# A change to a kernel

A Trainium2 kernel in raw Bass. Each change is traced through the code before it is run; then its result is given, and at the end why.

## The inputs

From the reference program:

~~~python
kernel_name = 'mk_sandwich_d1_jaxref_r4_19b08c'
~~~

The reference program's inputs, by name, type and shape:

~~~text
L0_attn_x: float32 [1, 2048, 512]
L0_attn_Wq: float32 [512, 512]
L0_attn_Wk: float32 [512, 512]
L0_attn_Wv: float32 [512, 512]
L0_attn_Wo: float32 [512, 512]
L0_attn_Wbeta: float32 [512, 16]
L0_attn_ln_w: float32 [16, 32]
L0_attn_ln_b: float32 [16, 32]
L0_attn_Wg1: float32 [512, 32]
L0_attn_Wg2: float32 [32, 512]
L0_attn_norm_w: float32 [512]
L0_ffn_gate_w: float32 [512, 1536]
L0_ffn_up_w: float32 [512, 1536]
L0_ffn_down_w: float32 [1536, 512]
L0_ffn_gate_scale: float32 [1536]
L0_ffn_up_scale: float32 [1536]
L0_ffn_down_scale: float32 [512]
~~~

## The kernel

This version passes the check below. Parts that the changes do not touch are left out, as marked.

~~~python
from contextlib import ExitStack
import numpy as np
import concourse.bass as bass
from concourse import mybir
F32 = mybir.dt.float32
F32R = mybir.dt.float32r
I32 = mybir.dt.int32
ALU = mybir.AluOpType
ACT = mybir.ActivationFunctionType
AX_X = mybir.AxisListType.X
P = 128
T, D = 2048, 512
H, DH = 16, 32
CH = 16
DG = 32
I = 1536
NT = T // P
NC = P // CH
KD = D // P
MI = I // P
RM = 2
NR = MI // RM
PAIR = 2 * P
# ... lines 24 to 29 stand in the diff
C_CHM = C_TRI + 64
C_ROW = C_CHM + 64
# ... lines 32 to 39 stand in the diff
        self.sem, self.names, self.next = sem, names.split(), 0
    def one(self, name):
        assert self.names[self.next] == name, (name, self.names[self.next])
        self.next = (self.next + 1) % len(self.names)
        return self.sem, 1
    def at(self, name, n):
        return len(self.names) * n + self.names.index(name) + 1
def begun(n):
    return not isinstance(n, int) or n >= 0
def build(nc, x, wq, wk, wv, wo, wbeta, wg1, wg2, norm_w, ln_w, ln_b, gate_w, up_w, down_w,
          gate_s, up_s, down_s, ln_wf, ln_bf, consts, out):
    ctx = ExitStack()
    with ctx:
        def sb(name, cols, dt=F32, rows=P):
            return ctx.enter_context(nc.sbuf_tensor(name, [rows, cols], dt))
        def sem(name):
            return ctx.enter_context(nc.semaphore(name))
# ... lines 57 to 60 left out
        nw, gs, us = sb("nw", KD), sb("gs", MI), sb("us", MI)
        ds = sb("ds", D)
        bR = sb("bR", 64)
        wF, bF, wbF = sb("wF", 4), sb("bF", 4), sb("wbF", 4)
        wK, w2K = sb("wK", 64), sb("w2K", 64)
        cst = sb("cst", NCONST)
        ident = cst[:, C_ID:C_ID + P]
        xt, xnT = sb("xt", D), sb("xnT", D)
        xn = dv = rT = sb("xn_dv_rT", D)
        qtok = kn = thT = sb("q_kn_th", D)
# ... lines 71 to 100 stand in the diff
        st["y"] = sb("st_y", 6)
        mv = {n: sb(f"mv_{n}", 2) for n in "pafy"}
        ve = {n: sb(f"ve_{n}", 1) for n in "pafy"}
# ... lines 104 to 106 left out
        kss, rk = sb("kss", H), sb("rk", H)
        qss, rq = sb("qss", H), sb("rq", H)
        oss, ro = sb("oss", H), sb("ro", H)
        pause = sb("pause", 1)
# ... lines 111 to 119 stand in the diff
        s_wk, s_wv, s_wq, s_wo = sem("s_wk"), sem("s_wv"), sem("s_wq"), sem("s_wo")
        s_stage = [sem(f"s_stage{n}") for n in range(len(wst))]
        s_magic, s_shift, s_quant = sem("s_magic"), sem("s_shift"), sem("s_quant")
        s_mask = sem("s_mask")
        s_zero = sem("s_zero")
        s_setup = sem("s_setup")
        s_x, s_out = sem("s_x"), sem("s_out")
        s_xr = [sem(f"s_xr{s}") for s in range(2)]
# ... lines 128 to 147 stand in the diff
        tail_g = Steps(sem("tail_g"), "ra nba rf nbf")
        pair_t = Steps(sem("pair_t"), "xT0 xT1")
        pair_a = Steps(sem("pair_a"), "xh x1h")
        pair_v = Steps(sem("pair_v"), "xl")
        ffn_t = Steps(sem("ffn_t"), "g u")
# ... lines 153 to 159 stand in the diff
        x_t = x.rearrange("(t p) d -> t p d", p=P)
        out_t = out.rearrange("(t p) d -> t p d", p=P)
        def rows(t):
            return t[:, :].rearrange("p (m e) -> p m e", e=DH)
        def heads(t):
            return t[:, :].rearrange("p (h e) -> p h e", e=DH)
        def wide(t, n=DH):
            return t.unsqueeze(2).broadcast_to([t.shape[0], t.shape[1], n])
        def feat(t):
            return t[:, :].rearrange("p (lo m c) -> p m lo c", lo=2, c=CH)
        def bdk(s):
            return BDk[s][:, :].rearrange("p (m gp r) -> p m gp r", gp=2, r=64)
# ... lines 172 to 178 stand in the diff
            for t in range(FILL):
# ... lines 180 to 189 left out
        def rounds(t, s, h):
# ... lines 191 to 199 stand in the diff
        UNITS = 3 * MI
        def units(t, j):
            c = NC * t + j if isinstance(t, int) else -1
            return [u for u in range(c * 3 // 2, (c + 1) * 3 // 2) if u < UNITS] if c >= 0 else []
        def last_units(t, j):
            return units(t, j - 1) if j else units(t - 1, NC - 1) if isinstance(t, int) and t else []
        block = ctx.enter_context(nc.Block())
        @block.sync
        def _(sp):
            def stage(u):
                src = (gate_w, up_w, down_w)[u % 3]
# ... lines 211 to 231 left out
            def body(t, s, h):
                norm, prep, scan, post, tail = live(t)
# ... lines 234 to 252 left out
        def _(pe):
            mm = nc.tensor.matmul
# ... lines 255 to 258 left out
            def turn(dst, src, one):
                for g in range(4):
                    ins = nc.tensor.transpose(dst[:, g * P:(g + 1) * P], src[:, g * P:(g + 1) * P], ident)
                ins.then_inc(*one)
# ... lines 263 to 274 left out
                    pe.wait_ge(prep_v.sem, prep_v.at("em", t - 1))
# ... lines 276 to 294 left out
                pe.wait_ge(prep_a.sem, prep_a.at("qT", t))
                turn(PA[1], qtok, prep_t.one("qT2"))
            def prep_vv(t):
                pe.wait_ge(prep_v.sem, prep_v.at("qR", t))
# ... lines 299 to 307 left out
                pe.wait_ge(prep_v.sem, prep_v.at("kR", t))
# ... lines 309 to 311 left out
            def prep_cen(t):
                pe.wait_ge(prep_a.sem, prep_a.at("rT", t))
                mm(PA[0][:, :], cst[:, C_CEN:C_CEN + P], rT[:, :], start=True, stop=True).then_inc(*prep_t.one("cen"))
            def prep_brow(t):
                pe.wait_ge(prep_v.sem, prep_v.at("rR", t))
                mm(PA[0][:, 0:P], cst[:, C_REP:C_REP + P], bx[:, :], start=True, stop=True).then_inc(*prep_t.one("brow"))
            def read_state(n, j, s):
# ... lines 319 to 322 left out
                if begun(c - 1):
# ... lines 324 to 330 stand in the diff
                    pe.wait_ge(diag_a.sem, diag_a.at(f"q{j // 4}", n))
                if begun(c - 1):
                    pe.wait_ge(scan_a.sem, scan_a.at("qh", c - 1))
                for gh in range(2):
                    for gp in range(2):
# ... lines 336 to 353 stand in the diff
                pe.wait_ge(post_v.sem, post_v.at("ogT", n))
# ... lines 355 to 403 left out
            def body(t, s, h):
                norm, prep, scan, post, tail = live(t)
                o = 1 - s
                ffn = rounds(t, s, h)
                for j in range(NC):
# ... lines 409 to 438 left out
                            ffn_u(*ffn[2])
# ... lines 440 to 446 stand in the diff
                        if s and is_pair(h - 1):
                            pair_xT(h - 1)
                    if j == 3 and prep:
# ... lines 450 to 482 left out
        def _(act):
            fn = nc.scalar.activation
# ... lines 485 to 494 left out
                    act.wait_ge(prep_v.sem, prep_v.at("thR", t - 1))
# ... lines 496 to 502 left out
                    act.wait_ge(prep_v.sem, prep_v.at("bx", t - 1))
# ... lines 504 to 507 left out
                    act.wait_ge(prep_v.sem, prep_v.at("rR", t - 1))
# ... lines 509 to 514 left out
            def prep_BDk(t, s):
                act.wait_ge(prep_t.sem, prep_t.at("kT1", t))
                if begun(NC * (t - 1) - 1):
                    act.wait_ge(scan_t.sem, scan_t.at("kh", NC * (t - 1) - 1))
                for h in range(4):
                    q = slice(32 * h, 32 * h + 32)
# ... lines 521 to 526 stand in the diff
                    ins = fn(rT[:, m * P:(m + 1) * P], PA[0][:, m * P:(m + 1) * P], ACT.Identity,
                             scale=wF[:, m:m + 1], bias=wbF[:, m:m + 1])
                ins.then_inc(*prep_a.one("rT"))
            def prep_th(t):
                act.wait_ge(prep_t.sem, prep_t.at("gate", t))
                fn(thT[:, :], PA[1][:, :], ACT.Tanh, scale=0.5).then_inc(*prep_a.one("th"))
            def diag_q(n, half, s):
                act.wait_ge(prep_a.sem, prep_a.at("qT", n))
                if begun(NC * (n - 1) + 4 * half + 3):
                    act.wait_ge(scan_t.sem, scan_t.at("qs", NC * (n - 1) + 4 * half + 3))
                for h in range(4):
                    q = slice(32 * h, 32 * h + 32)
                    ins = fn(bdq[q, half, :, :, own(h)],
                             qT[s][q, :].rearrange("p (g f j c) -> p f g j c", g=4, f=2, j=4)[:, half], ACT.Copy)
                ins.then_inc(*diag_a.one(f"q{half}"))
# ... lines 542 to 548 stand in the diff
                act.wait_ge(scan_t.sem, scan_t.at("qa", NC * n + j))
                if j == 0:
                    if begun(n - 2):
                        act.wait_ge(post_v.sem, post_v.at("n", n - 2))
                fn(chunk_cols(qhR[s], j), QH[:, 0:64].rearrange("p (gh e) -> p gh e", gh=2), ACT.Copy)\
                    .then_inc(*scan_a.one("qh"))
            def post_qsq(n, s):
                act.wait_ge(scan_a.sem, scan_a.at("qh", NC * n + NC - 1))
# ... lines 557 to 560 left out
                act.wait_ge(post_v.sem, post_v.at("og", n))
# ... lines 562 to 591 left out
            def pair_x1h(p):
# ... lines 593 to 595 left out
                for k in range(2):
                    ins = fn(x1h[k][:, :], x1[k][:, :], ACT.Copy)
                ins.then_inc(*pair_a.one("x1h"))
# ... lines 599 to 607 stand in the diff
                ins.then_inc(*ffn_a.one("silu"))
            def ffn_fh(p, r):
                c = NR * p + r
# ... lines 611 to 614 left out
            def body(t, s, h):
                norm, prep, scan, post, tail = live(t)
# ... lines 617 to 619 left out
                for j in range(NC):
                    if scan and (prep or j + 1 < NC):
                        act.wait_ge(scan_t.sem, scan_t.at("kh", NC * t + j))
                        if j + 1 < NC:
                            chunk_q(t, j + 1, s)
# ... lines 625 to 630 stand in the diff
# ... lines 631 to 635 left out
                    if j == 1:
                        if tail:
                            tail_xf(t - 2, s, h - 1)
                        if prep:
                            prep_q(t + 1)
# ... lines 641 to 646 stand in the diff
                            prep_ksq(t + 1)
                    if j == 3:
                        if prep:
# ... lines 650 to 652 left out
# ... lines 653 to 658 stand in the diff
                            post_osq(t - 1)
                        if prep:
                            diag_q(t + 1, 0, o)
                    if j == 5:
                        if prep:
                            prep_BDk(t + 1, o)
                        if 2 in ffn:
# ... lines 666 to 671 stand in the diff
# ... lines 672 to 684 left out
            def prologue():
# ... lines 686 to 692 left out
# ... lines 693 to 698 stand in the diff
# ... lines 699 to 701 left out
# ... lines 702 to 776 stand in the diff
# ... lines 777 to 779 left out
            def fin_ry(n):
                pool.wait_ge(fin_v.sem, fin_v.at("yve", n))
# ... lines 782 to 818 stand in the diff
                        if fin:
                            fin_ry(2 * (h - 2) + 1)
                        if norm:
# ... lines 822 to 832 stand in the diff
                pool.wait_ge(s_const, 16)
                norm_rs(0)
# ... lines 835 to 842 stand in the diff
            tt, ts, stt = nc.vector.tensor_tensor, nc.vector.tensor_scalar, nc.vector.scalar_tensor_tensor
            red = nc.vector.tensor_reduce
            def add_eps(dst, src, eps, one):
                ts(dst, src, eps, None, ALU.add).then_inc(*one)
            def norm_stats(src, k, steps, names, n):
                a, b, c, d = names
                nc.vector.bn_stats(st[k][:, :], src).then_inc(*steps.one(a))
                dve.wait_ge(steps.sem, steps.at(a, n))
                nc.vector.memset(pause[:, :], 0.0)
                nc.vector.bn_aggr(mv[k][:, :], st[k][:, :]).then_inc(*steps.one(b))
                dve.wait_ge(steps.sem, steps.at(b, n))
                ts(nm[k][:, :], mv[k][:, 0:1], -1.0, None, ALU.mult).then_inc(*steps.one(c))
# ... lines 855 to 858 left out
# ... lines 859 to 866 stand in the diff
                    dve.wait_ge(prep_t.sem, prep_t.at("brow", t - 1))
                for gh in range(2):
                    e = bt[:, :].rearrange("p (gp gh h) -> p gh gp h", gp=2, gh=2)[:, gh]
# ... lines 870 to 872 left out
                ins.then_inc(*prep_v.one("bx"))
            def turn(dst, src, one):
                nc.vector.transpose(rows(dst), feat(src)).then_inc(*one)
# ... lines 876 to 882 stand in the diff
                dve.wait_ge(prep_t.sem, prep_t.at("qT2", t))
                tt(heads(kn), heads(PA[0]), wide(rk[:, :]), ALU.mult).then_inc(*prep_v.one("kn"))
            def prep_d(t):
                dve.wait_ge(prep_v.sem, prep_v.at("kn", t))
                dve.wait_ge(prep_t.sem, prep_t.at("v", t))
# ... lines 888 to 897 stand in the diff
            def prep_eta(t, s):
                dve.wait_ge(prep_t.sem, prep_t.at("brow", t))
                tt(em.rearrange("p (m h) -> p m h", h=8), PA[0][:, 0:P].rearrange("p (m h) -> p m h", h=8),
                   cst[:, C_ROW:C_ROW + 8].unsqueeze(1).broadcast_to([P, 16, 8]), ALU.mult).then_inc(*prep_v.one("em"))
                dve.wait_ge(prep_v.sem, prep_v.at("em", t))
                red(etaR[:, s * 16:(s + 1) * 16], em.rearrange("p (m h) -> p m h", h=8), AX_X, ALU.add)\
                    .then_inc(*prep_v.one("er"))
                dve.wait_ge(prep_v.sem, prep_v.at("er", t))
                tt(etaM[:, s * 32:(s + 1) * 32].rearrange("p (m gp) -> p m gp", gp=2),
                   wide(etaR[:, s * 16:(s + 1) * 16], 2),
                   cst[:, C_GPM:C_GPM + 2].unsqueeze(1).broadcast_to([P, 16, 2]), ALU.mult).then_inc(*prep_v.one("eM"))
            def g2(t, w=DH):
                return t.rearrange("p (gh e) -> p gh e", e=w)
# ... lines 911 to 953 stand in the diff
                tt(S, S, dS.rearrange("p (g e) -> p g e", e=DH), ALU.add).then_inc(*scan_v.one("S"))
# ... lines 955 to 974 stand in the diff
            def post_ogT(n):
                dve.wait_ge(post_v.sem, post_v.at("on", n))
                nc.vector.transpose(feat(ogT), rows(o2)).then_inc(*post_v.one("ogT"))
# ... lines 978 to 1001 left out
            def ffn_fl(p, r):
                dve.wait_ge(ffn_a.sem, ffn_a.at("fh", NR * p + r))
                tt(fl[:, :], f[:, :], fh[:, :].bitcast(F32), ALU.subtract).then_inc(*low_v.one("fl"))
# ... lines 1005 to 1016 left out
            def magic(u):
# ... lines 1018 to 1020 left out
                m = wmg[u % 2]
                ts(m[:, :].bitcast(I32), wst[u % 3][:, :].bitcast(I32), 0x7F800000, 0x00400000,
# ... lines 1023 to 1028 stand in the diff
                    .then_inc(s_quant, 1)
            def body(t, s, h):
                norm, prep, scan, post, tail = live(t)
# ... lines 1032 to 1034 left out
                for j in range(NC):
                    if scan:
                        scan_front(t, j, s)
                        scan_back(t, j, s)
                    if j == 0 and post:
# ... lines 1040 to 1045 stand in the diff
                        ffn_f(*ffn[1])
                    if j == 4 and prep:
# ... lines 1048 to 1060 left out
                    if j == 0:
                        if tail:
                            tail_x1(t - 2, s)
                        if 0 in ffn:
# ... lines 1065 to 1070 stand in the diff
                        if fin:
                            fin_stats(2 * (h - 2))
# ... lines 1073 to 1078 stand in the diff
                            fin_out(2 * (h - 2), 0)
                            fin_y(2 * (h - 2) + 1, 1, h - 2)
                        if post:
                            post_og(t - 1, o)
                    if j == 4:
                        if prep:
                            prep_d(t + 1)
                        if post:
# ... lines 1087 to 1091 left out
                            x_stats(t + 2)
# ... lines 1093 to 1098 stand in the diff
                            fin_out(2 * (h - 2) + 1, 1)
                    if j == 7:
                        if prep:
                            prep_eta(t + 1, o)
# ... lines 1103 to 1119 stand in the diff
                prep_qR(0, 0)
                prep_kn(0)
# ... lines 1122 to 1127 stand in the diff
                dve.wait_ge(s_wo, 16)
# ... lines 1129 to 1131 left out
                ins.then_inc(s_setup, 1)
                dve.wait_ge(s_setup, 4)
                dve.wait_ge(s_mask, 2)
            timeline(body, prologue, dve)
def _consts():
    tok = np.arange(P)
    c, gp, h4 = tok % CH, tok // 64, tok // CH % 4
    table = np.zeros((P, NCONST), np.float32)
# ... lines 1140 to 1144 left out
    table[:, C_ROW:C_ROW + 8] = (gp[:, None] == col[None, :] // 4) & (h4[:, None] == col[None, :] % 4)
# ... lines 1146 to 1153 stand in the diff
    a = a.reshape(2, 2, 4, DH).transpose(0, 2, 1, 3)[:, :, None]
    return np.broadcast_to(a, (2, 4, CH, 2, DH)).reshape(P, 2 * DH)
# ... lines 1156 to 1168 left out
    ins = {
        "x": A["L0_attn_x"].reshape(T, D), "wq": columns(A["L0_attn_Wq"]),
        "wk": columns(A["L0_attn_Wk"]), "wv": columns(A["L0_attn_Wv"]),
        "wo": _by_feature(A["L0_attn_Wo"]).reshape(D, D), "wbeta": A["L0_attn_Wbeta"], "wg1": A["L0_attn_Wg1"], "wg2": columns(A["L0_attn_Wg2"]),
        "norm_w": _by_feature(A["L0_attn_norm_w"]).T, "ln_w": _by_row(A["L0_attn_ln_w"]),
        "ln_b": _by_row(A["L0_attn_ln_b"]), "gate_w": blocks(A["L0_ffn_gate_w"], I),
# ... lines 1175 to 1189 left out
~~~

## The check

Each version is built for the chip and then run in the instruction-level simulator with its race detector on. The run must end, and the outputs must be finite and agree with the reference within bounds. A version can fail by a data race, a semaphore race, a deadlock, NaN or inf, wrong values, a read of memory that it has not written, or a refusal by the build. The simulator fills memory that was never written with NaN and refuses most reads of bytes that still belong to an earlier tile. The race detector takes semaphore waits and drains, with what follows from them, as order. Queue order serves between TensorE's matmuls and transposes, except in the row-tile case below; on another engine it does not order a compute instruction's write after an earlier compute instruction's read, whatever the distance. It also counts as data races, when nothing orders them, two engines on one PSUM bank and 32-partition quadrant, reads included; two matmuls from different row tiles of one tiling mode into one bank and quadrant; and two Pool instructions in which different Q7 cores both read or both write the same 16 partitions, the cores being counted from each operand's start partition. A wait on an engine's compute instruction covers its earlier compute instructions. Most reads of SBUF or PSUM bytes last written under another tensor's name are refused, padding included.

## Change 1, to the kernel above

~~~diff
--- before.py
+++ after.py
@@ -24,6 +24,7 @@
 KAPPA = float(DH) ** 0.5
 EPS_LN = 1e-5
 EPS = 1e-6
+PAD = (DH * EPS / 2) ** 0.5
 C_ID = 0
 C_REP = C_ID + P
 C_TRI = C_REP + P
@@ -32,8 +33,9 @@
 C_GPM = C_ROW + 8
 C_HM = C_GPM + 2
 C_NH = C_HM + 4
-C_ONE = C_NH + 16
-C_CEN = C_ONE + 16
+C_ONE = C_NH + 1
+C_EPS = C_ONE + 1
+C_CEN = C_EPS + 3
 NCONST = C_CEN + P
 class Steps:
     def __init__(self, sem, names):
@@ -71,30 +73,30 @@
         g1T = sb("g1T", P, rows=DG)
         bt, bx = sb("bt", H), sb("bx", P)
         etaR, etaM = sb("etaR", 2 * 16), sb("etaM", 2 * 32)
-        qT, qR, rR, kR, thR = ([sb(f"{n}{s}", D) for s in range(2)] for n in ("qT", "qR", "rR", "kR", "thR"))
+        qT, qR, thR = ([sb(f"{n}{s}", D) for s in range(2)] for n in ("qT", "qR", "thR"))
+        rR, kR = sb("rR", D), sb("kR", D)
         BDk = [sb(f"BDk{s}", 2 * NC * 2 * 64) for s in range(2)]
         BDq = sb("BDq", 2 * NC * 2 * 64)
-        BDkR, ATB = sb("BDkR", 2 * P), sb("ATB", P)
+        BDkR = sb("BDkR", NC * P)
+        ATB = sb("ATB", P)
         SQ = sb("SQ", 4 * 48)
         SQv = SQ[:, :].rearrange("p (g e) -> p g e", g=4)
-        S = SQv[:, :, 0:DH]
-        ka, ysq = sb("ka", 2 * 48), sb("ysq", 2 * 33)
-        kav = ka[:, :].rearrange("p (gh e) -> p gh e", gh=2)
-        y, kq = kav[:, :, 0:DH], kav[:, :, DH:48]
-        PR, sums, u = sb("PR", 3 * 64), sb("sums", 8), sb("u", 64)
-        yy = sb("yy", 2 * 64)
-        em = PR[:, 0:P]
-        VX, VE = sb("VX", P), sb("VE", 64)
-        wR = VE
-        ss, rho, re, rec = sb("ss", 2), sb("rho", 2), sb("re", 4), sb("rec", 2)
+        S = SQv[:, :, CH:48]
+        work = sb("work", 5 * 64)
+        Pw, u, g, gy, t_ = (work[:, 64 * n:64 * (n + 1)] for n in range(5))
+        em = work[:, 0:P]
+        mP, dot = sb("mP", 2), sb("dot", 2)
+        VX = sb("VX", P)
+        wR = VX[:, 0:64]
+        sy, rho, rho2, re = sb("sy", 6), sb("rho", 2), sb("rho2", 2), sb("re", 4)
         qhR = [sb(f"qhR{s}", D) for s in range(2)]
         x1 = [sb(f"x1{s}", D) for s in range(2)]
         x1h = [sb(f"x1h{s}", D) for s in range(2)]
         o1, o2 = sb("o1", D), sb("o2", D)
         ogT = o1
         xh, xl = sb("xh", KD * PAIR, F32R), sb("xl", KD * PAIR, F32R)
+        fh, fl = sb("fh", D, F32R), sb("fl", D, F32R)
         f = sb("f", D)
-        fh, fl = sb("fh", D, F32R), sb("fl", D, F32R)
         yb = sb("yb", D)
         xn2 = [sb(f"xn2{s}", D) for s in range(2)]
         st = {n: sb(f"st_{n}", 6) for n in "paf"}
@@ -111,9 +113,9 @@
         wst = [x1h[0], x1h[1], xn2[1]]
         wmg = [yb, f]
         bank = [ctx.enter_context(nc.psum_tensor(f"bank{n}", [P, 512], F32)) for n in range(8)]
-        KA, dS = bank[0][:, 0:96], bank[0][:, 128:256]
+        KA, dS = bank[0][:, 0:100], bank[0][:, 128:256]
         KAv = KA.rearrange("p (gh e) -> p gh e", gh=2)
-        KH = KAv[:, :, 0:DH]
+        kq, KH, pads = KAv[:, :, 0:CH], KAv[:, :, CH:48], KAv[:, :, 48:50]
         QH = bank[1]
         PA, G, U4, Y = bank[2:4], bank[4], bank[5], bank[6:8]
         s_const, s_small = sem("s_const"), sem("s_small")
@@ -128,20 +130,20 @@
         norm_v = Steps(sem("norm_v"), "stats mv nm veps")
         norm_g = Steps(sem("norm_g"), "rs nb")
         norm_a = Steps(sem("norm_a"), "xn")
-        prep_v = Steps(sem("prep_v"), "kss kse qR kn d kR bx rR thR em er eM")
+        prep_v = Steps(sem("prep_v"), "kss qR kn d kR bx qb rR thR em er eM")
         prep_a = Steps(sem("prep_a"), "xnT q ksq qT BDk g1 beta rT th")
         prep_t = Steps(sem("prep_t"), "xnT q k qT1 qT2 v kT2 kT1 g1 beta dT gate cen brow")
-        prep_g = Steps(sem("prep_g"), "rk b1 qb")
+        prep_g = Steps(sem("prep_g"), "kse rk b1")
         diag_a = Steps(sem("diag_a"), "q0 q1")
+        kdiag_a = Steps(sem("kdiag_a"), "k0 k1 k2 k3")
         chunk_a = Steps(sem("chunk_a"), "q")
-        chunk_g = Steps(sem("chunk_g"), "kR at")
         scan_t = Steps(sem("scan_t"), "kh qs upd qa")
-        scan_v = Steps(sem("scan_v"), "y p ysq ry ss py sums u yy h0 h1 g0 g1 t0 t1 vx ve S")
-        scan_g = Steps(sem("scan_g"), "rho rec re")
+        scan_v = Steps(sem("scan_v"), "bn p m at u g0 g1 s0 s1 t0 t1 vx S")
+        scan_g = Steps(sem("scan_g"), "rho rho2 re")
         scan_a = Steps(sem("scan_a"), "qh")
-        post_v = Steps(sem("post_v"), "qss qse n og oss ose on ogT")
+        post_v = Steps(sem("post_v"), "qss n nw o og oss on ogT")
         post_a = Steps(sem("post_a"), "qsq osq")
-        post_g = Steps(sem("post_g"), "rq nw o ro")
+        post_g = Steps(sem("post_g"), "qse rq ose ro")
         tail_t = Steps(sem("tail_t"), "wo")
         tail_v = Steps(sem("tail_v"), "as aa anm ave x1 fs fa fnm fve")
         tail_a = Steps(sem("tail_a"), "xc xf")
@@ -153,7 +155,7 @@
         down_t = Steps(sem("down_t"), "dn")
         ffn_a = Steps(sem("ffn_a"), "silu fh")
         ffn_v = Steps(sem("ffn_v"), "f")
-        low_v, low_g = Steps(sem("low_v"), "fl"), Steps(sem("low_g"), "fl")
+        low_v = Steps(sem("low_v"), "fl")
         fin_v = Steps(sem("fin_v"), "y ys ya ynm yve out")
         fin_g = Steps(sem("fin_g"), "ry nby")
         fin_a = Steps(sem("fin_a"), "yc")
@@ -172,7 +174,7 @@
         bdq = BDq[:, :].rearrange("p (f g j r) -> p f g j r", f=2, g=4, j=4)
         def chunk_cols(t, j):
             return t[:, :].rearrange("p (gh j e) -> p gh j e", gh=2, e=DH)[:, :, j, :]
-        bdkr = BDkR[:, :].rearrange("p (gh r) -> p gh r", gh=2)
+        bdkr = BDkR[:, :].rearrange("p (gh j r) -> p gh j r", gh=2, r=P)
         FILL, DRAIN = 4, 4
         def timeline(body, prologue, eng):
             prologue()
@@ -191,9 +193,7 @@
             plan = [(h - 2, 5), (h - 1, 0), (h - 1, 1)] if s else [(h - 2, 2), (h - 2, 3), (h - 2, 4)]
             return {n: p for n, p in enumerate(plan) if is_pair(p[0])}
         def low(p, r):
-            if r % 3 == 2:
-                return low_v.sem, low_v.at("fl", 2 * p + r // 3)
-            return low_g.sem, low_g.at("fl", 4 * p + (r // 3 * 2 + r % 3))
+            return low_v.sem, low_v.at("fl", NR * p + r)
         def is_pair(p):
             return not isinstance(p, int) or 0 <= p < NT // 2
         atb = ATB[:, :].rearrange("p (gh r) -> p gh r", gh=2)
@@ -324,7 +324,7 @@
                     pe.wait_ge(scan_v.sem, scan_v.at("S", c - 1))
                 for gh in range(2):
                     for gp in range(2):
-                        ins = mm(KAv[gp * 64:(gp + 1) * 64, gh, :], bdk(s)[:, gh * NC + j, gp, :],
+                        ins = mm(KAv[gp * 64:(gp + 1) * 64, gh, 0:48], bdk(s)[:, gh * NC + j, gp, :],
                                  SQv[:, 2 * gh + gp, :], start=True, stop=True, skip_group_check=True)
                 ins.then_inc(*scan_t.one("kh"))
                 if j % 4 == 0:
@@ -336,18 +336,20 @@
                         ins = mm(QH[gp * 64:(gp + 1) * 64, gh * DH:(gh + 1) * DH], bdq[:, j // 4, 2 * gp + gh, j % 4, :],
                                  S[:, 2 * gh + gp, :], start=(gh == 0), stop=False, skip_group_check=True)
                 ins.then_inc(*scan_t.one("qs"))
-            def write_state(n, j):
+            def write_state(n, j, s):
                 c = NC * n + j
-                pe.wait_ge(chunk_g.sem, chunk_g.at("at", c))
+                if j % 2 == 0:
+                    pe.wait_ge(kdiag_a.sem, kdiag_a.at(f"k{j // 2}", n))
                 pe.wait_ge(scan_v.sem, scan_v.at("vx", c))
-                mm(dS[:, 0:64], bdkr[:, 0, :], VX[:, 0:64], start=True, stop=True)
-                pe.wait_ge(scan_v.sem, scan_v.at("ve", c))
-                ins = mm(dS[:, 64:128], bdkr[:, 1, :], VX[:, 64:128], start=True, stop=True)
+                for gh in range(2):
+                    e = slice(gh * 64, (gh + 1) * 64)
+                    ins = mm(dS[:, e], bdkr[:, gh, j % 4, :], VX[:, e], start=True, stop=True)
                 ins.then_inc(*scan_t.one("upd"))
                 for gh in range(2):
                     for gp in range(2):
                         p = slice(gp * 64, (gp + 1) * 64)
-                        ins = mm(QH[p, gh * DH:(gh + 1) * DH], atb[p, gh, :], VE[p, gh * DH:(gh + 1) * DH],
+                        v = slice((2 * gh + gp) * DH, (2 * gh + gp + 1) * DH)
+                        ins = mm(QH[p, gh * DH:(gh + 1) * DH], atb[p, gh, :], VX[p, v],
                                  start=False, stop=True, skip_group_check=True)
                 ins.then_inc(*scan_t.one("qa"))
             def post_wo(n):
@@ -440,7 +442,7 @@
                     if j == 7 and post:
                         post_wo(t - 1)
                     if scan:
-                        write_state(t, j)
+                        write_state(t, j, s)
                     if j == 1:
                         if 0 in ffn:
                             ffn_down(*ffn[0])
@@ -521,6 +523,18 @@
                     ins = fn(bdk(s)[q, :, :, own(h)].rearrange("p m gp c -> p gp m c"),
                              PA[0][q, :].rearrange("p (gp m c) -> p gp m c", gp=2, c=CH), ACT.Copy)
                 ins.then_inc(*prep_a.one("BDk"))
+            def diag_k(t, two):
+                act.wait_ge(prep_v.sem, prep_v.at("kR", t))
+                last = NC * t + 2 * two - 3
+                if begun(last):
+                    act.wait_ge(scan_t.sem, scan_t.at("upd", last))
+                place = slice(two % 2 * 2, two % 2 * 2 + 2)
+                js = slice(2 * two, 2 * two + 2)
+                for h in range(4):
+                    ins = fn(bdkr[:, :, place, h * DH:(h + 1) * DH],
+                             kR[:, :].rearrange("p (gh j e) -> p gh j e", gh=2, e=DH)[:, :, js], ACT.Identity,
+                             scale=cst[:, C_HM + h:C_HM + h + 1])
+                ins.then_inc(*kdiag_a.one(f"k{two}"))
             def prep_rT(t):
                 act.wait_ge(prep_t.sem, prep_t.at("dT", t))
                 for m in range(4):
@@ -542,7 +556,7 @@
             def chunk_q(n, j, s):
                 if j == 0:
                     act.wait_ge(prep_a.sem, prep_a.at("qT", n))
-                fn(SQ[:, :].rearrange("p (gh gp e) -> p gh gp e", gh=2, gp=2)[:, :, :, DH:48],
+                fn(SQ[:, :].rearrange("p (gh gp e) -> p gh gp e", gh=2, gp=2)[:, :, :, 0:CH],
                    qT[s][:, :].rearrange("p (gp gh j c) -> p j gh gp c", gp=2, gh=2, c=CH)[:, j], ACT.Copy)\
                     .then_inc(*chunk_a.one("q"))
             def take_qh(n, j, s):
@@ -599,9 +613,8 @@
             def ffn_silu(p, r):
                 c = NR * p + r
                 act.wait_ge(ffn_t.sem, ffn_t.at("g", c))
-                last = (p, r - 1) if r else (p - 1, NR - 1)
-                if begun(last[0]):
-                    act.wait_ge(*low(*last))
+                if begun(c - 1):
+                    act.wait_ge(low_v.sem, low_v.at("fl", c - 1))
                 for q in range(RM):
                     ins = fn(f[:, q * PAIR:(q + 1) * PAIR], G[:, q * PAIR:(q + 1) * PAIR], ACT.Silu,
                              scale=gs[:, RM * r + q:RM * r + q + 1])
@@ -625,6 +638,8 @@
                         else:
                             chunk_q(t + 1, 0, o)
                     if j == 0:
+                        if scan:
+                            diag_k(t, 1)
                         if prep:
                             prep_xnT(t + 1)
                         if post:
@@ -641,6 +656,8 @@
                         if scan:
                             diag_q(t, 1, s)
                     if j == 2:
+                        if scan:
+                            diag_k(t, 2)
                         if s and is_pair(h - 1):
                             pair_xh(h - 1)
                         if prep:
@@ -653,6 +670,8 @@
                         if fin:
                             fin_yc(2 * (h - 2), 0)
                     if j == 4:
+                        if scan:
+                            diag_k(t, 3)
                         if 1 in ffn:
                             ffn_fh(*ffn[1])
                         if post:
@@ -666,6 +685,7 @@
                             ffn_silu(*ffn[2])
                     if j == 6:
                         if prep:
+                            diag_k(t + 1, 0)
                             prep_rT(t + 1)
                             prep_th(t + 1)
                         if fin:
@@ -693,6 +713,8 @@
                 diag_q(0, 0, 0)
                 prep_BDk(0, 0)
                 prep_g1(0)
+                act.wait_ge(s_const, 16)
+                diag_k(0, 0)
                 act.wait_ge(s_setup, 1)
                 prep_rT(0)
                 prep_th(0)
@@ -702,75 +724,40 @@
         def _(pool):
             tt = nc.gpsimd.tensor_tensor
             def power(dst, src, n, one):
-                tt(dst, src, cst[:, C_NH:C_NH + n], ALU.pow).then_inc(*one)
+                tt(dst, src, cst[:, C_NH:C_NH + 1].broadcast_to([P, n]), ALU.pow).then_inc(*one)
             def scale_bias(k, steps, n, rs_name, nb_name):
                 power(rs[k][:, :], ve[k][:, :], 1, steps.one(rs_name))
                 pool.wait_ge(steps.sem, steps.at(rs_name, n))
                 tt(nb[k][:, :], nm[k][:, :], rs[k][:, :], ALU.mult).then_inc(*steps.one(nb_name))
+            def root(dst, src, eps, steps, add_name, name, n):
+                tt(src, src, cst[:, C_EPS + eps:C_EPS + eps + 1].broadcast_to([P, H]), ALU.add).then_inc(*steps.one(add_name))
+                pool.wait_ge(steps.sem, steps.at(add_name, n))
+                power(dst, src, H, steps.one(name))
             def norm_rs(t):
                 pool.wait_ge(norm_v.sem, norm_v.at("veps", t))
                 scale_bias("p", norm_g, t, "rs", "nb")
-            def ffn_fl(p, r):
-                pool.wait_ge(ffn_a.sem, ffn_a.at("fh", NR * p + r))
-                tt(fl[:, :], f[:, :], fh[:, :].bitcast(F32), ALU.subtract).then_inc(*low_g.one("fl"))
             def prep_rk(t):
-                pool.wait_ge(prep_v.sem, prep_v.at("kse", t))
-                power(rk[:, :], kss[:, :], H, prep_g.one("rk"))
-            def prep_qb(t, s):
-                pool.wait_ge(prep_v.sem, prep_v.at("qR", t))
-                m = qR[s][:, :].rearrange("p (gh j e) -> p gh j e", gh=2, e=DH)
-                tt(m, m, bR[:, :].rearrange("p (gh e) -> p gh e", gh=2).unsqueeze(2).broadcast_to([P, 2, NC, DH]),
-                   ALU.add).then_inc(*prep_g.one("qb"))
+                pool.wait_ge(prep_v.sem, prep_v.at("kss", t))
+                root(rk[:, :], kss[:, :], 0, prep_g, "kse", "rk", t)
             def prep_b1(t):
                 pool.wait_ge(prep_a.sem, prep_a.at("beta", t))
-                tt(bt[:, :], bt[:, :], cst[:, C_ONE:C_ONE + H], ALU.add).then_inc(*prep_g.one("b1"))
-            def chunk_kR(n, j, s):
-                c = NC * n + j
-                if j == 0:
-                    pool.wait_ge(prep_v.sem, prep_v.at("kR", n))
-                if begun(c - 1):
-                    pool.wait_ge(scan_t.sem, scan_t.at("upd", c - 1))
-                for gh in range(2):
-                    k = rows(kR[s])[:, gh * NC + j, :]
-                    ins = tt(bdkr[:, gh, :].rearrange("p (h d) -> p h d", h=4),
-                             k.unsqueeze(1).broadcast_to([P, 4, DH]),
-                             wide(cst[:, C_HM:C_HM + 4]), ALU.mult)
-                ins.then_inc(*chunk_g.one("kR"))
+                tt(bt[:, :], bt[:, :], cst[:, C_ONE:C_ONE + 1].broadcast_to([P, H]), ALU.add).then_inc(*prep_g.one("b1"))
             def scan_rho(n, j, s):
                 c = NC * n + j
-                pool.wait_ge(scan_v.sem, scan_v.at("ss", c))
-                if begun(c - 1):
-                    pool.wait_ge(scan_v.sem, scan_v.at("ve", c - 1))
-                power(rho[:, :], ss[:, :], 2, scan_g.one("rho"))
+                pool.wait_ge(scan_v.sem, scan_v.at("bn", c))
+                power(rho[:, :], sy[:, :].rearrange("p (gh k) -> p gh k", gh=2)[:, :, 2], 2, scan_g.one("rho"))
+                pool.wait_ge(scan_g.sem, scan_g.at("rho", c))
+                tt(rho2[:, :], rho[:, :], rho[:, :], ALU.mult).then_inc(*scan_g.one("rho2"))
                 if j == 0:
                     pool.wait_ge(prep_v.sem, prep_v.at("eM", n))
-                pool.wait_ge(scan_g.sem, scan_g.at("rho", c))
-                m = etaR[:, s * 16:s * 16 + 16].rearrange("p (gh j) -> p gh j", gh=2)[:, :, j]
-                tt(rec[:, :], rho[:, :], m, ALU.mult).then_inc(*scan_g.one("rec"))
                 m = etaM[:, s * 32:s * 32 + 32].rearrange("p (gh j gp) -> p gh j gp", gh=2, gp=2)[:, :, j, :]
                 tt(re[:, :].rearrange("p (gh gp) -> p gh gp", gh=2), wide(rho[:, :], 2), m, ALU.mult).then_inc(*scan_g.one("re"))
-            def chunk_at(n, j):
-                c = NC * n + j
-                pool.wait_ge(scan_v.sem, scan_v.at("y", c))
-                tt(atb.rearrange("p gh (h c) -> p gh h c", c=CH),
-                   kq.unsqueeze(2).broadcast_to([P, 2, 4, CH]),
-                   cst[:, C_TRI:C_TRI + 64].rearrange("p (h c) -> p h c", c=CH).unsqueeze(1)
-                   .broadcast_to([P, 2, 4, CH]), ALU.mult).then_inc(*chunk_g.one("at"))
             def post_rq(n):
-                pool.wait_ge(post_v.sem, post_v.at("qse", n))
-                power(rq[:, :], qss[:, :], H, post_g.one("rq"))
-            def post_nw(n):
-                pool.wait_ge(post_v.sem, post_v.at("n", n))
-                m = o2[:, :].rearrange("p (gh j e) -> p gh j e", gh=2, e=DH)
-                tt(m, m, wK[:, :].rearrange("p (gh e) -> p gh e", gh=2).unsqueeze(2).broadcast_to([P, 2, NC, DH]),
-                   ALU.mult).then_inc(*post_g.one("nw"))
-            def post_o(n, s):
-                pool.wait_ge(post_g.sem, post_g.at("nw", n))
-                pool.wait_ge(prep_g.sem, prep_g.at("qb", n))
-                tt(o2[:, :], o2[:, :], qR[s][:, :], ALU.add).then_inc(*post_g.one("o"))
+                pool.wait_ge(post_v.sem, post_v.at("qss", n))
+                root(rq[:, :], qss[:, :], 1, post_g, "qse", "rq", n)
             def post_ro(n):
-                pool.wait_ge(post_v.sem, post_v.at("ose", n))
-                power(ro[:, :], oss[:, :], H, post_g.one("ro"))
+                pool.wait_ge(post_v.sem, post_v.at("oss", n))
+                root(ro[:, :], oss[:, :], 2, post_g, "ose", "ro", n)
             def tail_ra(n):
                 pool.wait_ge(tail_v.sem, tail_v.at("ave", n))
                 scale_bias("a", tail_g, n, "ra", "nba")
@@ -782,37 +769,22 @@
                 scale_bias("y", fin_g, n, "ry", "nby")
             def body(t, s, h):
                 norm, prep, scan, post, tail = live(t)
-                o = 1 - s
                 fin = s and is_pair(h - 2)
-                ffn = rounds(t, s, h)
                 for j in range(NC):
                     if scan:
                         scan_rho(t, j, s)
-                        chunk_at(t, j)
                     if j == 0 and tail:
                         tail_ra(t - 2)
-                    for u in last_units(t, j):
-                        pool.wait_ge(s_magic, u + 1)
-                        tt(wst[u % 3][:, :], wst[u % 3][:, :], wmg[u % 2][:, :], ALU.add).then_inc(s_shift, 1)
                     if j == 1:
                         if tail:
                             tail_rf(t - 2)
                         if post:
                             post_rq(t - 1)
-                    if j == 2:
-                        if post:
-                            post_nw(t - 1)
                     if j == 3:
                         if fin:
                             fin_ry(2 * (h - 2))
-                        if post:
-                            post_o(t - 1, o)
                         if prep:
                             prep_rk(t + 1)
-                    if j == 4 and 1 in ffn:
-                        ffn_fl(*ffn[1])
-                    if j == 7 and 2 in ffn:
-                        ffn_fl(*ffn[2])
                     if j == 5 and post:
                         post_ro(t - 1)
                     if j == 6:
@@ -822,11 +794,6 @@
                             norm_rs(t + 2)
                         if prep:
                             prep_b1(t + 1)
-                            prep_qb(t + 1, o)
-                    if scan and j + 1 < NC:
-                        chunk_kR(t, j + 1, s)
-                    if prep and j + 1 == NC:
-                        chunk_kR(t + 1, 0, o)
             def prologue():
                 for b in (BDk[0], BDq, BDk[1]):
                     nc.gpsimd.memset(b[:, :], 0.0).then_inc(s_zero, 1)
@@ -835,8 +802,6 @@
                 prep_rk(0)
                 norm_rs(1)
                 prep_b1(0)
-                prep_qb(0, 0)
-                chunk_kR(0, 0, 0)
             timeline(body, prologue, pool)
         @block.vector
         def _(dve):
@@ -859,8 +824,6 @@
             def prep_kss(t):
                 dve.wait_ge(prep_a.sem, prep_a.at("ksq", t))
                 red(kss[:, :], heads(dv), AX_X, ALU.add).then_inc(*prep_v.one("kss"))
-                dve.wait_ge(prep_v.sem, prep_v.at("kss", t))
-                add_eps(kss[:, :], kss[:, :], EPS, prep_v.one("kse"))
             def prep_bx(t):
                 dve.wait_ge(prep_g.sem, prep_g.at("b1", t))
                 if begun(t - 1):
@@ -876,7 +839,7 @@
             def prep_qR(t, s):
                 dve.wait_ge(prep_t.sem, prep_t.at("qT2", t))
                 if begun(t - 2):
-                    dve.wait_ge(post_g.sem, post_g.at("o", t - 2))
+                    dve.wait_ge(post_v.sem, post_v.at("o", t - 2))
                 turn(qR[s], PA[1], prep_v.one("qR"))
             def prep_kn(t):
                 dve.wait_ge(prep_g.sem, prep_g.at("rk", t))
@@ -888,10 +851,12 @@
                 tt(dv[:, :], kn[:, :], PA[1][:, :], ALU.subtract).then_inc(*prep_v.one("d"))
             def prep_kR(t, s):
                 dve.wait_ge(prep_t.sem, prep_t.at("kT2", t))
-                turn(kR[s], PA[1], prep_v.one("kR"))
+                if begun(t - 1):
+                    dve.wait_ge(kdiag_a.sem, kdiag_a.at("k3", t - 1))
+                turn(kR, PA[1], prep_v.one("kR"))
             def prep_rR(t, s):
                 dve.wait_ge(prep_t.sem, prep_t.at("cen", t))
-                turn(rR[s], PA[0], prep_v.one("rR"))
+                turn(rR, PA[0], prep_v.one("rR"))
             def prep_thR(t, s):
                 dve.wait_ge(prep_a.sem, prep_a.at("th", t))
                 turn(thR[s], thT, prep_v.one("thR"))
@@ -911,43 +876,41 @@
             def scan_front(n, j, s):
                 c = NC * n + j
                 dve.wait_ge(scan_t.sem, scan_t.at("kh", c))
-                nc.vector.tensor_copy(ka[:, :], KA).then_inc(*scan_v.one("y"))
-                tt(g2(PR[:, 0:64]), g2(w2K[:, :]), KH, ALU.mult).then_inc(*scan_v.one("p"))
-                dve.wait_ge(scan_v.sem, scan_v.at("y", c))
-                tt(g2(ysq[:, :], 33)[:, :, 0:DH], y, y, ALU.mult).then_inc(*scan_v.one("ysq"))
+                nc.vector.bn_stats(sy[:, :], KAv[:, :, CH:50].rearrange("p gh e -> p e gh")).then_inc(*scan_v.one("bn"))
+                tt(g2(Pw), g2(w2K[:, :]), KH, ALU.mult).then_inc(*scan_v.one("p"))
+                dve.wait_ge(scan_v.sem, scan_v.at("p", c))
+                red(mP[:, :], g2(Pw), AX_X, ALU.add).then_inc(*scan_v.one("m"))
+                tt(atb.rearrange("p gh (h c) -> p gh h c", c=CH),
+                   kq.unsqueeze(2).broadcast_to([P, 2, 4, CH]),
+                   cst[:, C_TRI:C_TRI + 64].rearrange("p (h c) -> p h c", c=CH).unsqueeze(1)
+                   .broadcast_to([P, 2, 4, CH]), ALU.mult).then_inc(*scan_v.one("at"))
+                dve.wait_ge(scan_v.sem, scan_v.at("m", c))
+                stt(out=g2(u), in0=wide(mP[:, :]), scalar=-1.0 / DH, in1=g2(Pw),
+                    op0=ALU.mult, op1=ALU.add).then_inc(*scan_v.one("u"))
+            def scan_back(n, j, s):
+                c = NC * n + j
                 if j == 0:
                     dve.wait_ge(prep_v.sem, prep_v.at("rR", n))
-                tt(g2(PR[:, 128:192]), chunk_cols(rR[s], j), y, ALU.mult).then_inc(*scan_v.one("ry"))
-                dve.wait_ge(scan_v.sem, scan_v.at("ysq", c))
-                red(ss[:, :], g2(ysq[:, :], 33), AX_X, ALU.add).then_inc(*scan_v.one("ss"))
-                dve.wait_ge(scan_v.sem, scan_v.at("p", c))
-                tt(g2(PR[:, 64:128]), g2(PR[:, 0:64]), y, ALU.mult).then_inc(*scan_v.one("py"))
-                dve.wait_ge(scan_v.sem, scan_v.at("py", c))
-                red(sums[:, 0:6], PR[:, :].rearrange("p (g e) -> p g e", e=DH), AX_X, ALU.add)\
-                    .then_inc(*scan_v.one("sums"))
-                dve.wait_ge(scan_v.sem, scan_v.at("sums", c))
-                stt(out=g2(u[:, :]), in0=wide(sums[:, 0:2]), scalar=1.0 / DH, in1=g2(PR[:, 0:64]),
-                    op0=ALU.mult, op1=ALU.subtract).then_inc(*scan_v.one("u"))
-                tt(yy[:, :].rearrange("p (k gh e) -> p k gh e", k=2, gh=2),
-                   sums[:, 2:6].rearrange("p (k gh) -> p k gh", k=2).unsqueeze(3).broadcast_to([P, 2, 2, DH]),
-                   y.unsqueeze(1).broadcast_to([P, 2, 2, DH]), ALU.mult).then_inc(*scan_v.one("yy"))
-            def scan_back(n, j, s):
-                c = NC * n + j
+                dve.wait_ge(scan_v.sem, scan_v.at("u", c))
                 dve.wait_ge(scan_g.sem, scan_g.at("rho", c))
-                r_j = chunk_cols(rR[s], j)
-                for before, after, add, op in (("yy", "h", g2(yy[:, 64:128]), ALU.add), ("h", "g", g2(u[:, :]), ALU.add),
-                                               ("g", "t", r_j, ALU.subtract)):
-                    for gh in range(2):
-                        dve.wait_ge(scan_v.sem, scan_v.at(before if before == "yy" else f"{before}{gh}", c))
-                        e = slice(gh * DH, (gh + 1) * DH)
-                        stt(out=yy[:, e], in0=yy[:, e], scalar=rho[:, gh:gh + 1], in1=add[:, gh, :],
-                            op0=ALU.mult, op1=op).then_inc(*scan_v.one(f"{after}{gh}"))
+                r_j = chunk_cols(rR, j)
+                for gh in range(2):
+                    stt(out=g2(g)[:, gh], in0=g2(u)[:, gh], scalar=rho[:, gh:gh + 1], in1=r_j[:, gh, :],
+                        op0=ALU.mult, op1=ALU.add).then_inc(*scan_v.one(f"g{gh}"))
+                dve.wait_ge(scan_g.sem, scan_g.at("rho2", c))
+                for gh in range(2):
+                    dve.wait_ge(scan_v.sem, scan_v.at(f"g{gh}", c))
+                    stt(out=g2(gy)[:, gh], in0=g2(g)[:, gh], scalar=rho2[:, gh:gh + 1], in1=KH[:, gh, :],
+                        op0=ALU.mult, op1=ALU.mult, accum_out=dot[:, gh:gh + 1]).then_inc(*scan_v.one(f"s{gh}"))
+                for gh in range(2):
+                    dve.wait_ge(scan_v.sem, scan_v.at(f"s{gh}", c))
+                    stt(out=g2(t_)[:, gh], in0=KH[:, gh, :], scalar=dot[:, gh:gh + 1], in1=g2(g)[:, gh],
+                        op0=ALU.mult, op1=ALU.subtract).then_inc(*scan_v.one(f"t{gh}"))
                 dve.wait_ge(scan_v.sem, scan_v.at("t1", c))
                 dve.wait_ge(scan_g.sem, scan_g.at("re", c))
                 tt(VX[:, :].rearrange("p (gh gp e) -> p gh gp e", gh=2, gp=2),
-                   g2(yy[:, 0:64]).unsqueeze(2).broadcast_to([P, 2, 2, DH]),
+                   g2(t_).unsqueeze(2).broadcast_to([P, 2, 2, DH]),
                    g2(re[:, :], 2).unsqueeze(3).broadcast_to([P, 2, 2, DH]), ALU.mult).then_inc(*scan_v.one("vx"))
-                tt(g2(VE[:, :]), g2(yy[:, 0:64]), wide(rec[:, :]), ALU.mult).then_inc(*scan_v.one("ve"))
             def scan_state(n, j):
                 c = NC * n + j
                 dve.wait_ge(scan_t.sem, scan_t.at("upd", c))
@@ -955,20 +918,30 @@
             def post_qss(n):
                 dve.wait_ge(post_a.sem, post_a.at("qsq", n))
                 red(qss[:, :], rows(o1), AX_X, ALU.add).then_inc(*post_v.one("qss"))
-                dve.wait_ge(post_v.sem, post_v.at("qss", n))
-                add_eps(qss[:, :], qss[:, :], DH * EPS, post_v.one("qse"))
             def post_n(n, s):
                 dve.wait_ge(post_g.sem, post_g.at("rq", n))
                 tt(rows(o2), rows(qhR[s]), wide(rq[:, :]), ALU.mult).then_inc(*post_v.one("n"))
+            def prep_qb(t, s):
+                dve.wait_ge(prep_v.sem, prep_v.at("qR", t))
+                m = qR[s][:, :].rearrange("p (gh j e) -> p gh j e", gh=2, e=DH)
+                tt(m, m, bR[:, :].rearrange("p (gh e) -> p gh e", gh=2).unsqueeze(2).broadcast_to([P, 2, NC, DH]),
+                   ALU.add).then_inc(*prep_v.one("qb"))
+            def post_nw(n):
+                dve.wait_ge(post_v.sem, post_v.at("n", n))
+                m = o2[:, :].rearrange("p (gh j e) -> p gh j e", gh=2, e=DH)
+                tt(m, m, wK[:, :].rearrange("p (gh e) -> p gh e", gh=2).unsqueeze(2).broadcast_to([P, 2, NC, DH]),
+                   ALU.mult).then_inc(*post_v.one("nw"))
+            def post_o(n, s):
+                dve.wait_ge(post_v.sem, post_v.at("nw", n))
+                dve.wait_ge(prep_v.sem, prep_v.at("qb", n))
+                tt(o2[:, :], o2[:, :], qR[s][:, :], ALU.add).then_inc(*post_v.one("o"))
             def post_og(n, s):
-                dve.wait_ge(post_g.sem, post_g.at("o", n))
+                dve.wait_ge(post_v.sem, post_v.at("o", n))
                 stt(out=o2[:, :], in0=thR[s][:, :], scalar=1.0, in1=o2[:, :], op0=ALU.add, op1=ALU.mult)\
                     .then_inc(*post_v.one("og"))
             def post_oss(n):
                 dve.wait_ge(post_a.sem, post_a.at("osq", n))
                 red(oss[:, :], rows(o1), AX_X, ALU.add).then_inc(*post_v.one("oss"))
-                dve.wait_ge(post_v.sem, post_v.at("oss", n))
-                add_eps(oss[:, :], oss[:, :], 4 * DH * EPS, post_v.one("ose"))
             def post_on(n):
                 dve.wait_ge(post_g.sem, post_g.at("ro", n))
                 tt(rows(o2), rows(o2), wide(ro[:, :]), ALU.mult).then_inc(*post_v.one("on"))
@@ -1023,6 +996,9 @@
                    ALU.bitwise_and, ALU.bitwise_or).then_inc(s_mask, 1)
                 dve.wait_ge(s_mask, u + 3)
                 ts(m[:, :], m[:, :], 1.5 * 2.0 ** -6, 2.0 ** 20, ALU.max, ALU.mult).then_inc(s_magic, 1)
+            def shift(u):
+                dve.wait_ge(s_magic, u + 1)
+                tt(wst[u % 3][:, :], wst[u % 3][:, :], wmg[u % 2][:, :], ALU.add).then_inc(s_shift, 1)
             def quantize(u):
                 dve.wait_ge(s_shift, u + 1)
                 tt((GW, UW, DW)[u % 3][:, u // 3 * D:(u // 3 + 1) * D], wst[u % 3][:, :], wmg[u % 2][:, :], ALU.subtract)\
@@ -1040,6 +1016,10 @@
                         post_qss(t - 1)
                     if j == 1 and 0 in ffn:
                         ffn_fl(*ffn[0])
+                    if j == 4 and 1 in ffn:
+                        ffn_fl(*ffn[1])
+                    if j == 7 and 2 in ffn:
+                        ffn_fl(*ffn[2])
                     if j == 2 and fin:
                         fin_y(2 * (h - 2), 0, h - 2)
                     if j == 3 and 1 in ffn:
@@ -1065,6 +1045,7 @@
                             ffn_f(*ffn[0])
                     if j == 1 and post:
                         post_n(t - 1, o)
+                        post_nw(t - 1)
                     if j == 2:
                         if s and is_pair(h - 1):
                             pair_xl(h - 1)
@@ -1073,6 +1054,8 @@
                         if prep:
                             prep_kss(t + 1)
                     if j == 3:
+                        if post:
+                            post_o(t - 1, o)
                         if prep:
                             prep_qR(t + 1, o)
                         if fin:
@@ -1093,6 +1076,7 @@
                     if j == 6:
                         if prep:
                             prep_bx(t + 1)
+                            prep_qb(t + 1, o)
                         if 2 in ffn:
                             ffn_f(*ffn[2])
                         if fin:
@@ -1103,17 +1087,19 @@
                         if post:
                             tail_stats(t - 1)
                     for u in last_units(t, j):
+                        shift(u)
                         quantize(u)
                     for u in units(t, j):
                         magic(u)
             def prologue():
                 nc.vector.memset(S, 0.0).then_inc(s_mask, 1)
-                nc.vector.memset(g2(ysq[:, :], 33)[:, :, DH:DH + 1], DH * EPS).then_inc(s_mask, 1)
+                nc.vector.memset(pads[:, :, 0:1], PAD)
+                nc.vector.memset(pads[:, :, 1:2], -PAD).then_inc(s_mask, 1)
                 x_stats(0)
                 dve.wait_ge(s_small, 16 * 11)
                 tt(wbF[:, :], wF[:, :], bF[:, :], ALU.mult).then_inc(s_setup, 1)
-                ts(wK[:, :], wR[:, :], KAPPA, None, ALU.mult).then_inc(s_setup, 1)
-                stt(out=w2K[:, :], in0=wR[:, :], scalar=KAPPA, in1=wR[:, :], op0=ALU.mult, op1=ALU.mult)\
+                ts(wK[:, :], wR, KAPPA, None, ALU.mult).then_inc(s_setup, 1)
+                stt(out=w2K[:, :], in0=wR, scalar=KAPPA, in1=wR, op0=ALU.mult, op1=ALU.mult)\
                     .then_inc(s_setup, 1)
                 x_stats(1)
                 prep_kss(0)
@@ -1122,6 +1108,7 @@
                 prep_d(0)
                 prep_kR(0, 0)
                 prep_bx(0)
+                prep_qb(0, 0)
                 prep_rR(0, 0)
                 prep_thR(0, 0)
                 prep_eta(0, 0)
@@ -1146,8 +1133,10 @@
     table[:, C_ROW:C_ROW + 8] *= KAPPA
     table[:, C_GPM:C_GPM + 2] = gp[:, None] == np.arange(2)[None, :]
     table[:, C_HM:C_HM + 4] = h4[:, None] == np.array([0, 2, 1, 3])[None, :]
-    table[:, C_NH:C_NH + 16] = -0.5
-    table[:, C_ONE:C_ONE + 16] = 1.0
+    table[:, C_NH] = -0.5
+    table[:, C_ONE] = 1.0
+    for n, eps in enumerate((EPS, DH * EPS, 4 * DH * EPS)):
+        table[:, C_EPS + n] = eps
     table[:, C_CEN:C_CEN + P] = np.eye(P) - (tok[:, None] // DH == tok[None, :] // DH) / DH
     return table
 def _by_row(a):
~~~

### Trace

1. Hunks in order.
 - Constants: `PAD`; C_NH and C_ONE shrink to one column; three C_EPS columns.
 - Buffers: rR and kR become single; BDkR grows to NC*P; S moves to columns 16:48 of SQ; `work`, mP, dot, sy and rho2 replace ka, ysq, PR, sums, yy, VE, ss and rec; wR moves into VX.
 - PSUM: KA is 100 columns, with kq, KH and pads as views.
 - Step names: kse, qse, ose, at, qb, nw and o change engine; kdiag_a is new; chunk_g and low_g go.
 - PE: kh writes 0:48; write_state waits kdiag_a and reads VX for qa.
 - ACT: diag_k; chunk_q at 0:CH; the silu wait is simplified.
 - Pool: `root`, rho2; chunk_kR, chunk_at, shift, fl, qb, nw and o are removed.
 - DVE: takes these over, except chunk_kR, and gets a new scan_front and scan_back.

2. PSUM columns. KAv has 50 columns per gh: 0..49 and 50..99. Matmuls write 0:48 of each, so columns 0..47 and 50..97; pads are 48, 49, 98, 99; dS starts at 128. Does `start=True` destroy the pads? The Trainium skill's PSUM page says that first_mm clears bits over the bank, not data, and that VectorE writes leave the bits alone. Nothing accumulates onto the pads. They keep ±PAD for all 128 chunks.

3. Are the pads written before bn and before PE touches bank 0? The DVE memsets come first in the prologue, and the last raises s_mask to 2; `dve.wait_ge(s_mask, 2)` precedes the timeline body. PE waits `prep_v.at("kR", t)` in its preparation for t=0, and that DVE instruction is later than the memsets, so the first kh is ordered after them. `magic` still waits u+3, so the count of 2 is right.

4. Bank 0, PE against DVE. KH is now read directly from PSUM until t1. `upd` waits vx(c), which covers t0, t1, bn, p and at. scan_state reads dS after upd. kh(c+1) waits S(c). No overlap is left.

5. Operand legality on DVE. Each new instruction has at most one PSUM tensor input: p (w2K, KH), at (kq, cst), s (g, KH), t (KH, g). rho, rho2 and dot are SBUF pointers. bn_stats takes [P,34,2] from PSUM into [P,6]; whether the builder takes that rank is not shown, and the Trainium skill does not say how bn_stats lays out its result. With alternate elements in two groups, gh is innermost, so gh0 is even and gh1 odd; index 2 of each three is the sum of squared deviations. 2·PAD² = DH·EPS, the old pad. The deviation equals the old sum of squares only if y has zero mean: S starts at 0, r passes C_CEN, u is P minus its mean, and y times a dot is centred, so every update is centred.

6. Arithmetic. Old: t = rho²·y·(rho·ΣPy + Σry) + rho·(mean−P) − r. New: u = P−mean; g = rho·u + r; dot = rho²·Σ g·y, where Σ(P−mean)y = ΣPy for centred y; t = y·dot − g. Equal. At c=0, y=0: dot=0 and t=−r both ways, and rho is finite, about 177.

7. qa uses `VX[p, v]` with v=(2gh+gp)·32 in place of VE. VX = t·rho·etaM, and etaM is etaR masked by gp on the partitions; on partitions 64gp..64gp+63 the mask is 1. Same values. S at 16:48, chunk_q at 0:16 and KH at 16:48 agree.

8. Scan scratch hazards.
 - sy(c+1) against Pool's read for rho(c): DVE waited rho(c).
 - rho, rho2 and re written at c+1: Pool waits bn(c+1), behind vx(c) in the DVE queue; bn(c+1) also follows DVE's wait on re(c), closing Pool's own read of rho for re(c).
 - Pw and u: `u` and `g0`/`g1` are waited. g and dot: t1 is waited. t_: vx reaches PE's upd wait, then kh(c+1), which DVE waits.
 - ATB and VX: kh(c) follows qa(c−1) on PE, and the skill's tensor page has MATMULs completing in order.
 - em shares Pw and u; prep_eta comes after scan_back(7), and `er` is waited before eM.

9. Single rR. prep_rR(t+1) must emit after bx and qb, because `one` asserts the name order. bx and qb are in the second j==6 block, so rR comes at j=7 at the earliest, behind scan_back(t,7) at the loop's top, whose g0 and g1 are waited there. No chunk of t reads the new rR.

10. kR and BDkR. Four places per gh, 2·4·128=1024 columns. t=0: prologue k0 fills places 0,1; at j=0 k1 has last=−1 and fills 2,3; at j=2 k2 waits upd(1); at j=4 k3 waits upd(3). At j=6 k0 of t=1 waits upd(5), whose chunks 4,5 used places 0,1. Then k1 of t=1 waits upd(7), chunks 6,7. All match. PE waits k0 at j=0, k1 at 2, k2 at 4, k3 at 6, and each is issued by ACT two steps sooner. ACT has already waited kh(8t+j), which implies upd(8t+j−1), so no cycle. DVE's kR(t+1) waits k3(t), issued at ACT j=4; its reads of kR end there. k0(t+1) waits kR(t+1), and ACT's BDk at j=5 already depends on kT1. At t=15 prep is false and no k0 is issued. Every block is fully written by the HM multiply, and ACT waits s_const first.

11. Step orders. prep_v: kss j2, qR j3, kn, d, kR, bx, qb at j6, then rR, thR, eta. The prologue is the same. post_v: qss, n, nw, o, og, oss, on, ogT. post_g: qse rq ose ro. prep_g: kse rk b1. scan_v's 13 names match emission.

12. `root` adds in place on Pool with a wait before pow. DVE rewrites kss, qss and oss only after kn, n and on waited rk, rq and ro. Epsilon indices 0, 1, 2 match the old EPS, DH·EPS, 4·DH·EPS. post_o(t−1) at j3 comes before prep_qR(t+1), which waits o(t−1), so the DVE does not wait on its own future.

13. ffn_fl on DVE: at j4 it waits fh from ACT j4, where kh(8t+4), diag_k and ffn_f (DVE j3) precede; at j7 it follows ffn_f at j6. Does ACT's fh need S of that chunk? No. The low_v index NR·p+r follows the round order (p,2),(p,3),(p,4),(p,5),(p+1,0). ACT's fh(j6) line is left out.

14. shift on DVE waits s_magic u+1, quantize waits s_shift u+1; in order. wR in VX: its reads by ts and stt are covered by `dve.wait_ge(s_setup, 4)` before the first vx. Space: rR and kR give back 4 KiB, BDkR takes 3 KiB; no growth.

15. Weighing: no fault was found in the printed lines. The riskiest new access is DVE's long direct reading of KH in bank 0, closed by `pe.wait_ge(scan_v.sem, scan_v.at("vx", c))` and the S(c−1) wait. The residual doubt is bn_stats on a three-dimensional transposed view. The forecast is a pass.

Verdict before the run: it passes the check (chance of passing: 82 in 100).

### Result

The version passed the check.

## Why change 1 passed

A near version failed with a data race:

~~~text
RaceCondition: Single-core race (core 0)
READ(qR0) without proper synchronization with prior op WRITE(qR0) which is DVE instruction #274, but this READ is only synchronized with DVE instructions through #272.
Prior Instruction I-6382 : DVE StreamTranspose wait:S[prep_t]>=33 out=[dt.float32@qR0_set:[[512, 128], [1, 512]]] in=[dt.float32@bank3_set:[[512, 128], [16, 16], [256, 2], [1, 16]]]  update:S[prep_v]++1
Current Instruction I-6385 : DVE TensorTensor wait:S[prep_v]>=7 out=[dt.float32@o2_set:[[512, 128], [1, 512]]] in=[dt.float32@o2_set:[[512, 128], [1, 512]], dt.float32@qR0_set:[[512, 128], [1, 512]]] op=AluOpType.add  update:S[post_v]++1
~~~

From that version to this one:

~~~diff
--- before.py
+++ after.py
@@ -839,4 +839,6 @@
             def prep_qR(t, s):
                 dve.wait_ge(prep_t.sem, prep_t.at("qT2", t))
+                if begun(t - 2):
+                    dve.wait_ge(post_v.sem, post_v.at("o", t - 2))
                 turn(qR[s], PA[1], prep_v.one("qR"))
             def prep_kn(t):
@@ -1053,4 +1055,6 @@
                             prep_kss(t + 1)
                     if j == 3:
+                        if post:
+                            post_o(t - 1, o)
                         if prep:
                             prep_qR(t + 1, o)
@@ -1059,5 +1063,4 @@
                             fin_y(2 * (h - 2) + 1, 1, h - 2)
                         if post:
-                            post_o(t - 1, o)
                             post_og(t - 1, o)
                     if j == 4:
~~~

The easiest break is the reuse of `qR[o]`. In `body(t, s, h)`, `post_o(t - 1, o)` reads the slot that `prep_qR(t + 1, o)` overwrites. The change moves `post_o` from Pool to DVE, so both now sit on one queue and their printed order matters.

This version issues `post_o` first. `prep_qR` then runs `dve.wait_ge(post_v.sem, post_v.at("o", t - 2))`; called with t+1, that is o(t−1), the reader itself. The wait is needed because, by the check's text, DVE queue order does not order a write after an earlier read.

The near version lacks the wait and issues `post_o` after `prep_qR`. In its message, I-6382 waits prep_t≥33, which is 14·2+5, so qT2 of tile 2. I-6385 waits prep_v≥7, which is qb of tile 0. So `post_o(0, 0)` reads qR0 after tile 2's transpose was issued, and all its waits together cover DVE only through #272 while the writer is #274. The message and the check's text decide this.

Even if ordered, that read would take tile 2's values (not run). For a read soon after a same-engine write, the Vector page warns that DRAIN does not make it safe.

On a chip. No chip run of this version is shown, and a pass in the simulator leaves that open.

The trace in hindsight. The forecast was right. Step 12 decided it: it recorded that `post_o` precedes `prep_qR` and that `prep_qR` waits o(t−1). It used that order only to exclude a self-wait and never said that both calls touch `qR[o]`, so the main risk was closed half in words. Step 15 called the reading of KH in bank 0 riskiest; the near run points to `qR` instead.

The counts hold: 128 chunks, 34 rows in the bn_stats view, 13 scan_v names, 1024 BDkR columns.

The pass settles, for the simulator, step 5's doubt over bn_stats on the transposed view and its layout. Step 13 rested on left-out fh lines, and step 9 partly on the unseen place of `prep_rR`.

To carry over. When a reader of a double-buffered tile moves onto the engine that refills it, check that the read of tile t−1 is issued before the refill for t+1 and that the refill comes behind a wait that covers that read (on its own step or on one that follows from it, such as a later compute step of the engine) or an explicit drain. A wait on the old tile's producer does not cover the refill.
